# A change to a kernel

A Trainium2 kernel in raw Bass. Each change is traced through the code before it is run; then its result is given, and at the end why.

## The inputs

From the reference program:

~~~python
kernel_name = 'mk_gnn_preln_d1_gnn_r8_3e21d9'
~~~

The reference program's inputs, by name, type and shape:

~~~text
x: float32 [12500, 256]
src: int32 [212500]
dst: int32 [212500]
edge_attr_64: float32 [212500, 64]
edge_weight: float32 [212500]
L0_gnn_w1: float32 [64, 256]
L0_gnn_b1: float32 [256]
L0_gnn_w2: float32 [256, 256]
L0_gnn_b2: float32 [256]
L0_gnn_ln_w: float32 [256]
L0_gnn_ln_b: float32 [256]
L0_gnn_wq: float32 [256, 256]
L0_gnn_bq: float32 [256]
L0_gnn_wk: float32 [256, 256]
L0_gnn_bk: float32 [256]
L0_gnn_wv: float32 [256, 256]
L0_gnn_bv: float32 [256]
L0_gnn_wo: float32 [256, 256]
L0_gnn_bo: float32 [256]
L0_gnn_gate: float32 [1]
~~~

## The kernel

This version passes the check below. Parts that the changes do not touch are left out, as marked.

~~~python
from contextlib import ExitStack
import concourse.bass as bass
from concourse import mybir
F32 = mybir.dt.float32
BF16 = mybir.dt.bfloat16
I16 = mybir.dt.int16
I32 = mybir.dt.int32
ALU = mybir.AluOpType
ACT = mybir.ActivationFunctionType
AX_X = mybir.AxisListType.X
P = 128
N = 12500
E = 212500
H = 256
# ... lines 15 to 40 left out
NB = 9
# ... lines 42 to 47 left out
DEPTH = 8
UNITS = -(-((E + BUCKETS * (UNIT - 1)) // UNIT) // DEPTH) * DEPTH
# ... lines 50 to 53 left out
TAB = 3 * H
# ... lines 55 to 58 left out
LAG = 3
QLAG = 1
# ... lines 61 to 63 left out
QC = 7
QCHUNKS = BUCKETS // QC
QAHEAD = 4
def build(nc, x, src, dst, rbf, weight, w1, b1, w2, b2, ln_w, ln_b, wq, bq, wk, bk, wv, bv, wo, bo, gate, out):
# ... lines 68 to 71 left out
    with ExitStack() as ctx:
        def sb(name, shape, dt, stack=ctx):
            return stack.enter_context(nc.sbuf_tensor(name, shape, dt))
# ... lines 75 to 79 left out
        unit_bucket = sb("unit_bucket", [1, UNITS + 2 * DEPTH], I32)
        prep(nc, sem, x, src, dst, rbf, weight, w1, b1, w2, b2, ln_w, ln_b, wq, bq, wk, bk, wv, bv, wo, bo,
             gate, recs, table, queries, base, ident, iota1, wos, unit_bucket)
        aggr = sb("aggr", [P, BUCKETS + QLAG, H], F32)
        edges(nc, sem, recs, table, queries, ident, iota1, unit_bucket, aggr)
        finish(nc, sem, base, out, ident, wos, aggr)
def prep(nc, sem, x, src, dst, rbf, weight, w1, b1, w2, b2, ln_w, ln_b, wq, bq, wk, bk, wv, bv, wo, bo,
         gate, recs, table, queries, base, ident, iota1, wos, unit_bucket):
    with ExitStack() as st:
        def sb(name, shape, dt=F32):
            return st.enter_context(nc.sbuf_tensor(name, shape, dt))
        def ps(name, shape, dt=F32):
            return st.enter_context(nc.psum_tensor(name, shape, dt))
# ... lines 93 to 109 left out
        both = sb("both", [P, VBUCKETS // 2])
# ... lines 111 to 146 left out
        kvx = sb("kvx", [P, NB, TAB])
        qf = sb("qf", [P, NB, H])
        xnT = sb("xnT", [P, NB, 2, P])
        early = kvx[:].rearrange("p t f -> p (t f)")
# ... lines 151 to 165 left out
        rT_ps = ps("rT_ps", [P, 4 * P])
        hid_ps = [ps(f"hid_ps{h}", [P, 4 * P]) for h in range(2)]
        w_ps = [ps(f"w_ps{k}", [P, 2, H]) for k in range(2)]
        tq_ps = ps("tq_ps", [P, 4 * P])
        kv_ps = ps("kv_ps", [P, 4 * P])
        cs_ps = ps("cs_ps", [P, TMAX])
# ... lines 172 to 202 left out
        def _(sp):
# ... lines 204 to 221 left out
            def load(g, q, turned):
                if turned is not None:
                    sp.wait_ge(s["rbf_turned"], turned)
                of = rbf_v[:, g * GC:(g + 1) * GC, :] if isinstance(g, int) else rbf_v[:, bass.ds(g * GC, GC), :]
# ... lines 226 to 239 left out
        def _(pool):
# ... lines 241 to 266 left out
            for c in range(ZPIECES):
                pool.indirect_dma_start(pieces, bass.IndirectOffsetOnAxis(ap=last_piece[:, c:c + 1], axis=0),
# ... lines 269 to 274 left out
            def scatter(g, k):
# ... lines 276 to 280 left out
                for t in range(LASTC if tail else GC):
                    pool.indirect_dma_start(recs, bass.IndirectOffsetOnAxis(ap=slot_i[:, q, t:t + 1], axis=0),
                                            rows[:, q, t, :], None).then_inc(scattered[q], 16)
                if tail:
                    pool.indirect_dma_start(recs, bass.IndirectOffsetOnAxis(ap=slot_i[0:TAIL, q, LASTC:LASTC + 1], axis=0),
# ... lines 286 to 296 left out
        def _(dve):
# ... lines 298 to 306 left out
            dve.tensor_scalar(cut[:, 0:BUCKETS], ids[:, 0:BUCKETS], -1.0, 0.5, ALU.mult, ALU.add).then_inc(s["bucket_ready"], 1)
# ... lines 308 to 315 left out
            link(dve.tensor_scalar(worth, pair_i, float(PAIR - 1), 1.0, ALU.mult, ALU.add))
            def tally(m, q):
                dve.scalar_tensor_tensor(equal[:, q * CPAD:(q + 1) * CPAD], pair, ids[:, bass.ds(m, 1)], worth, ALU.is_equal, ALU.mult,
                                         accum_out=both[:, bass.ds(m, 1)]).then_inc(s["tallied"], 1)
# ... lines 320 to 336 left out
            dve.tensor_scalar(count[:, VBUCKETS:], count[:, VBUCKETS:], 0.5, None, ALU.mult).then_inc(s["tallied"], 1)
# ... lines 338 to 344 left out
            link(dve.scalar_tensor_tensor(run[:, 0:BUCKETS], units_f[:], float(UNIT), tq_ps[:, 0:BUCKETS], ALU.mult, ALU.add))
            link(dve.tensor_copy(fill_f[:], kv_ps[:, 0:BUCKETS]))
            dve.scalar_tensor_tensor(fill_f[:], units_f[:], float(UNIT), fill_f[:], ALU.mult, ALU.add).then_inc(s["filled_to"], 1)
            dve.wait_ge(s["ends_turned"], 1)
            link(dve.tensor_copy(end_col[:], cs_ps[0:BUCKETS, 0:1]))
            link(dve.tensor_scalar(last_unit[:], end_col[:], float(ZPIECES), -float(ZPIECES), ALU.mult, ALU.add))
            link(dve.tensor_scalar(last_unit[:], last_unit[:], 0.0, None, ALU.max))
            link(dve.tensor_scalar(full_pieces[:], cs_ps[0:BUCKETS, 3 * P:3 * P + 1], 1.0 / ZROWS, -1.0, ALU.mult, ALU.add))
            link(dve.scalar_tensor_tensor(full_pieces[:], last_unit[:], -1.0, full_pieces[:], ALU.mult, ALU.add))
            link(dve.tensor_scalar(piece_f[:], piece[0:BUCKETS, :], full_pieces[:, 0:1], float(UNITS * ZPIECES), ALU.is_le, ALU.mult))
# ... lines 355 to 357 left out
            def compare(b, m, chunk, nth):
# ... lines 359 to 362 left out
                dve.tensor_scalar(eq[:, m, 0:T], bucket[:, c0:c0 + T], ids[:, bass.ds(b, 1)], None, ALU.is_equal).then_inc(s["compared"], 1)
            def count_up(b, m, chunk, nth):
# ... lines 365 to 369 left out
                dve.tensor_tensor_scan(cs_ps[:, 0:T], eq[:, m, 0:T], eq[:, m, 0:T], run[:, bass.ds(b, 1)], ALU.add, ALU.max).then_inc(s["scanned"], 1)
            def settle(b, m, chunk, nth):
# ... lines 372 to 376 left out
                dve.tensor_copy(run[:, bass.ds(b, 1)], cs_ps[:, T - 1:T]).then_inc(s["settled"], 1)
# ... lines 378 to 383 left out
            def row_pick(n):
                if n > 1:
                    dve.wait_ge(s["row_summed"], n - 1)
                for c in range(RB // QB):
                    dve.wait_ge(s["row_ranked"], n * (RB // QB) + c + 1)
                    of = rank_ps[c][:, 0:QB * BUCKETS].rearrange("p (r b) -> p r b", r=QB)
                    dve.tensor_tensor(prod[:, n % 2, c * QB:(c + 1) * QB], eqT[:, n % 2, c * QB:(c + 1) * QB], of, ALU.mult).then_inc(s["row_prod"], 1)
# ... lines 391 to 400 left out
            dve.tensor_scalar(meta[:, :, 2], src_i, 1.0, 1.0, ALU.mult, ALU.add).then_inc(s["meta_ready"], 1)
            dve.wait_ge(s["edges_loaded"], 16 * 4)
            dve.tensor_scalar(meta[:, :, 1], dst_i, 1.0, 1.0, ALU.mult, ALU.add).then_inc(s["meta_ready"], 1)
# ... lines 404 to 414 left out
            for k, of in enumerate((kv_ps, tq_ps)):
                dve.tensor_scalar(unit_bucket[:, LAG + 1 + k * HU:LAG + 1 + (k + 1) * HU], of[0:1, 0:HU], float(BUCKETS - 1), None, ALU.min)
            dve.memset(unit_bucket[:, 0:LAG + 1], 0)
            dve.memset(unit_bucket[:, LAG + 1 + UNITS:], 0).then_inc(s["unit_ready"], 1)
# ... lines 419 to 432 left out
            def normaliser(i, lo, h):
# ... lines 434 to 436 left out
                dve.tensor_tensor(r2[:, h, 0:n], r0[:, h, 0:n], r0[:, h, 0:n], ALU.mult).then_inc(s["small"], 1)
                dve.wait_ge(s["small"], c + 1)
                dve.tensor_tensor(r2[:, h, 0:n], r2[:, h, 0:n], ve[:, h, 0:n], ALU.mult).then_inc(s["small"], 1)
                dve.wait_ge(s["small"], c + 2)
                dve.tensor_scalar(r2[:, h, 0:n], r2[:, h, 0:n], -0.5, 1.5, ALU.mult, ALU.add).then_inc(s["small"], 1)
                dve.wait_ge(s["small"], c + 3)
                dve.tensor_tensor(rs[:, h, 0:n], r0[:, h, 0:n], r2[:, h, 0:n], ALU.mult).then_inc(s["small"], 1)
                dve.wait_ge(s["small"], c + 4)
                dve.scalar_tensor_tensor(nb[:, h, 0:n], mv[:, h, 0:n, 0], -1.0, rs[:, h, 0:n], ALU.mult, ALU.mult).then_inc(s["small"], 1)
# ... lines 446 to 466 left out
            def finish_xn(i, lo, k):
                n = tiles_of(lo - 1)
                if k == 0:
                    dve.wait_ge(s["z_done"], i * NB if lo < BATCHES else BUCKETS)
                    dve.tensor_tensor(hg[:, 0:n], hg[:, 0:n], lnw_b[:].unsqueeze(1).to_broadcast([P, n, H]), ALU.mult).then_inc(s["lnw_done"], 1)
                if k == 2:
# ... lines 473 to 475 left out
                    dve.tensor_tensor(kvx[:, 0:n, 2 * H:3 * H], hg[:, 0:n], lnb_b[:].unsqueeze(1).to_broadcast([P, n, H]), ALU.add).then_inc(s["xn_done"], 1)
            def tables(i, lo, t):
                c = (i - 1) * NB + t
                dve.wait_ge(s["kv_done"], c + 1)
                dve.tensor_tensor(kvx[:, t, 0:2 * H], kv_ps[:, 0:2 * H], bkv_b[:], ALU.add).then_inc(s["kv_out"], 1)
# ... lines 481 to 524 left out
        def _(pe):
# ... lines 526 to 541 left out
            for n in range(P // RB):
                pe.wait_ge(s["row_eq"], n + 1)
                for c in range(RB // QB):
                    if n:
                        pe.wait_ge(s["row_prod"], (n - 1) * (RB // QB) + c + 1)
                    pe.matmul(rank_ps[c][:, 0:QB * BUCKETS], tri_inc[:], eqT[:, n % 2, c * QB:(c + 1) * QB].rearrange("p r b -> p (r b)"),
                              start=True, stop=False, skip_group_check=True)
                    for r in range(QB):
                        p = n * RB + c * QB + r
                        m = pe.matmul(rank_ps[c][:, r * BUCKETS:(r + 1) * BUCKETS], ident[:, p:p + 1].to_broadcast([P, P]), run[:, 0:BUCKETS],
                                      start=False, stop=(r == QB - 1), skip_group_check=True)
                    m.then_inc(s["row_ranked"], 1)
                for r in range(RB):
                    p = n * RB + r
                    m = pe.matmul(cs_ps[:, 2 * P:2 * P + BUCKETS], single[:, P - 1 - p:2 * P - 1 - p], eqT[:, n % 2, r], start=(p == 0), stop=(p == P - 1), skip_group_check=True)
# ... lines 557 to 560 left out
            def turn(g, k, i, final):
# ... lines 562 to 576 left out
            def filters(g, k, j):
# ... lines 578 to 581 left out
                for h in range(2):
                    for c in range(2):
                        m = pe.matmul(w_ps[j % 2][:, h, :], hid[:, k % 2, c, h, j * P:(j + 1) * P], w2s[:, c, :],
                                      start=(h == 0 and c == 0), stop=(c == 1), skip_group_check=True)
                m.then_inc(s["w_done"], 1)
            def node_turn(i, lo, t):
# ... lines 588 to 595 left out
                for k in range(2):
                    m = pe.transpose(tq_ps[:, k * P:(k + 1) * P], kvx[:, t, 2 * H + k * P:2 * H + (k + 1) * P], ident[:])
# ... lines 598 to 612 left out
            turn(0, 0, 0, False)
            turn(1, 1, 0, False)
# ... lines 615 to 617 left out
            def body(i, lo):
                end = lo == BODIES - 1
                for k in range(BODY):
# ... lines 621 to 629 left out
                    if more2:
                        turn(g + 2, k + 2, i, end and k + 2 == BODY - 1)
# ... lines 632 to 643 left out
        def _(act):
            def load_x(batch, lo):
                n = tiles_of(lo)
                if lo < BATCHES - 1:
                    rows_x = x[batch * NB * P:(batch + 1) * NB * P, :] if isinstance(batch, int) else x[bass.ds(batch * (NB * P), NB * P), :]
# ... lines 649 to 656 left out
            def tally(b, q, n):
                if n is not None:
                    act.wait_ge(s["counted"], n)
                act.activation(tallied[:, q * CPAD:(q + 1) * CPAD], bucket[:], ACT.Sign, bias=cut[:, bass.ds(b, 1)],
                               accum_out=above[:, bass.ds(b, 1)]).then_inc(s["counted"], 1)
# ... lines 662 to 668 left out
            act.activation(wkvs[:, :, H:2 * H], wkvs[:, :, H:2 * H], ACT.Copy, scale=gate_b[:, 0:1]).then_inc(s["gated"], 1)
            act.activation(bkv_b[:, H:2 * H], bkv_b[:, H:2 * H], ACT.Copy, scale=gate_b[:, 0:1]).then_inc(s["gated"], 1)
            act.wait_ge(s["meta_ready"], 4)
            def evacuate(g, k):
# ... lines 673 to 675 left out
                act.activation(rT[:, k % 2, :], rT_ps[:], ACT.Copy).then_inc(s["rT_out"], 1)
# ... lines 677 to 683 left out
            def place(g, k, i, lo):
# ... lines 685 to 687 left out
                act.activation(rows[:, q, :, H:REC], meta[:, bass.ds(g * GC, GC), :], ACT.Copy)
                act.activation(slot_i[:, q, :], pos[:, bass.ds(g * GC, GC)], ACT.Copy, bias=-1.0).then_inc(s["placed"], 1)
            def prepare(i, lo, k):
                n = tiles_of(lo)
                if k == 6:
                    act.wait_ge(s["small"], i * 10 + 5)
                    if lo >= 1:
                        act.wait_ge(s["xn_done"], i)
                if k in (6, 7):
                    for t in range(0, 5) if k == 6 else range(5, n):
                        act.activation(hg[:, t, :], xg[:, t, :], ACT.Relu, bias=nb[:, 0, t:t + 1], scale=rs[:, 0, t:t + 1]).then_inc(s["h_done"], 1)
                if k == 12:
                    act.wait_ge(s["base_done"], i + 1)
                    to = base[bass.ds(i * (NB * P), n * P), :].rearrange("(t p) f -> p t f", p=P)
                    act.dma_start(to, xg[:, 0:n, :]).then_inc(s["base_stored"], 16)
                if k == 13 and lo < BATCHES - 1:
                    act.wait_ge(s["base_stored"], i * 16 + 16)
                    load_x(i + 1, lo + 1)
                if k == 14:
                    act.wait_ge(s["small"], i * 10 + 10)
                if k in (14, 15):
                    for t in range(0, 5) if k == 14 else range(5, n):
                        act.activation(hg[:, t, :], hg[:, t, :], ACT.Identity, bias=nb[:, 1, t:t + 1], scale=rs[:, 1, t:t + 1]).then_inc(s["z_done"], 1)
            def store(i, lo):
                n = tiles_of(lo - 1)
                c = i * NB if lo < BATCHES else BUCKETS
                to = bass.ds((i - 1) * (NB * P), n * P)
                act.wait_ge(s["kv_out"], c)
                act.dma_start(table[to, :].rearrange("(t p) f -> p t f", p=P), kvx[:, 0:n, :]).then_inc(s["table_stored"], 16)
            def store_queries(i, lo):
                n = tiles_of(lo - 2)
                to = bass.ds((i - 2) * (NB * P), n * P)
                act.wait_ge(s["q_out"], (i - 1) * NB if lo <= BATCHES else BUCKETS)
                act.dma_start(queries[to, :].rearrange("(t p) f -> p t f", p=P), qf[:, 0:n, :]).then_inc(s["q_stored"], 16)
            evacuate(0, 0)
            silu(0, 0, 0)
            silu(0, 0, 1)
            evacuate(1, 1)
            settled = (0, BUCKETS, 2 * BUCKETS, 2 * BUCKETS + 100, 2 * BUCKETS + 200)
            def body(i, lo):
                end = lo == BODIES - 1
                for c, (begun, _) in enumerate(CHUNKS):
                    if lo == begun and c == 0:
                        act.wait_ge(s["first_placed"], 1)
                    elif lo == begun:
                        act.wait_ge(s["settled"], settled[c])
                for k in range(BODY):
                    g = i * BODY + k
                    t = TILE_SLOTS.index(k) if 1 <= lo <= BATCHES and k in TILE_SLOTS[:tiles_of(lo - 1)] else None
                    more, more2 = not (end and k + 1 >= BODY), not (end and k + 2 >= BODY)
                    if more:
                        silu(g + 1, k + 1, 0)
                    place(g, k, i, lo)
                    if more:
                        silu(g + 1, k + 1, 1)
                    if more2:
                        evacuate(g + 2, k + 2)
                    if t is not None:
                        act.wait_ge(s["xnt_ps"], (i - 1) * NB + t + 1)
                        act.activation(xnT[:, t].rearrange("p k e -> p (k e)"), tq_ps[:, 0:H], ACT.Copy).then_inc(s["xnt_sb"], 1)
                    if lo < BATCHES:
                        prepare(i, lo, k)
                    if k == BODY - 1 and 1 <= lo <= BATCHES:
                        store(i, lo)
                    if k == 4 and 2 <= lo <= BATCHES + 1:
                        store_queries(i, lo)
            bodies(act, body)
            act.wait_ge(s["base_stored"], 16 * BATCHES)
            act.wait_ge(s["table_stored"], 16 * BATCHES)
            act.wait_ge(s["q_stored"], 16 * BATCHES)
def edges(nc, sem, recs, table, queries, ident, iota1, unit_bucket, aggr):
    with ExitStack() as st:
        def sb(name, shape, dt=F32):
            return st.enter_context(nc.sbuf_tensor(name, shape, dt))
        def ps(name, shape, dt=F32):
            return st.enter_context(nc.psum_tensor(name, shape, dt))
        rec = sb("urec", [P, DEPTH, 2, REC])
        dst_i = sb("udst", [P, DEPTH, 2], I32)
        zeros_bf = sb("uzeros_bf", [P, H], BF16)
        kvx = sb("ukvx", [P, DEPTH, 2, TAB])
        iota_bf = sb("uiota_bf", [P, P], BF16)
        ohb = sb("uonehot_bf", [P, DEPTH, 2, P], BF16)
# ... lines 770 to 783 stand in the diff
            "qk_done", "phys_done", "scored", "weighted", "max_done", "exp_ready", "recip_done", "share_ready",
            "av_done", "ag_waited", "ag_done", "kept", "q_waited")}
        rec_in = [sem(f"u_rec_in{k}") for k in range(DEPTH)]
# ... lines 787 to 793 stand in the diff
        def bank(number):
            return ag_ps[:, bass.ds(nc.s_assert_within(number & (BANKS - 1), 0, BANKS - 1, skip_runtime_bounds_check_because="the mask leaves no more"), 1), 0:H].rearrange("p a f -> p (a f)")
        def turns(eng, body, asking=None):
            for k in range(DEPTH):
                body(k, k, 0, True, False)
            begin = 1
            if asking is not None:
                with eng.Fori(1, ASKING) as i:
                    for k in range(DEPTH):
                        asking(i, k)
                        body(i * DEPTH + k, k, i, False, False)
                begin = ASKING
                asking(ASKING, None)
            with eng.Fori(begin, TURNS - 1) as i:
                for k in range(DEPTH):
                    body(i * DEPTH + k, k, i, False, False)
            for k in range(DEPTH):
                body((TURNS - 1) * DEPTH + k, k, TURNS - 1, False, True)
        def ahead(fn, n, u, k, i, first, last):
            if not (last and k + n >= DEPTH):
                fn(u + n, (k + n) % DEPTH, i + (k + n) // DEPTH, first and k + n < DEPTH)
        def behind(fn, n, u, k, i, first):
            if not (first and k < n):
                fn(u - n, (k - n) % DEPTH, i - (k < n), first)
        block = st.enter_context(nc.Block())
        @block.sync
        def _(sp):
            sp.dma_start(aggr[:, QLAG:QLAG + QC, :], q_v[:, 0:QC, :]).then_inc(q_in, 16)
            def ask(i, k):
                if k == 0:
                    sp.wait_ge(q_in, i * 16 + 32)
                    sp.dma_start(aggr[:, bass.ds(i * QC + (QLAG + QAHEAD * QC), QC), :], q_v[:, bass.ds(i * QC + QAHEAD * QC, QC), :]).then_inc(q_in, 16)
            def unit(u, k, i, first, last):
                if not first:
                    sp.wait_ge(s["phys_done"], u - (DEPTH - 1))
                    sp.wait_ge(s["weighted"], u - (DEPTH - 1))
                    sp.wait_ge(s["cut_ready"], u - (DEPTH - 1))
                sp.dma_start(rec[:, k], rec_v[u] if isinstance(u, int) else rec_v[bass.ds(u, 1)].rearrange("a p j f -> p (a j) f")).then_inc(rec_in[k], 16)
                if first and k == DEPTH - 1:
                    sp.wait_ge(q_in, 16)
                    sp.dma_start(aggr[:, QLAG + QC:QLAG + QAHEAD * QC, :], q_v[:, QC:QAHEAD * QC, :]).then_inc(q_in, 16)
                    sp.wait_ge(q_in, 32)
                    sp.dma_start(aggr[:, QLAG + QAHEAD * QC:QLAG + (QAHEAD + 1) * QC, :], q_v[:, QAHEAD * QC:(QAHEAD + 1) * QC, :]).then_inc(q_in, 16)
            turns(sp, unit, ask)
        @block.gpsimd
        def _(pool):
            def gather(u, k, i, first):
                if first:
                    pool.wait_ge(s["blank"], u + 1)
                else:
                    pool.wait_ge(s["ag_done"], u - (DEPTH - 1))
                pool.wait_ge(s["dst_ready"], u + 1)
                pool.sem_inc(s["dst_waited"], 1)
                for j in range(2):
                    pool.indirect_dma_start(kvx[:, k, j, :], None, table,
                                            bass.IndirectOffsetOnAxis(ap=dst_i[:, k, j:j + 1], axis=0),
                                            bounds_check=NPAD - 1, oob_is_err=False).then_inc(kvx_in[k], 16)
            for k in range(GATHER_AHEAD):
                gather(k, k, 0, True)
            def unit(u, k, i, first, last):
                ahead(gather, GATHER_AHEAD, u, k, i, first, last)
            turns(pool, unit)
        @block.scalar
        def _(act):
            def destinations(u, k, i, first):
                act.wait_ge(rec_in[k], i * 16 + 16)
# ... lines 860 to 868 stand in the diff
                    act.wait_ge(s["ag_done"], u - (DEPTH - 1))
                for j in range(2):
                    m = act.activation(ohc[:, k, j, :], ohb[:, k, j, :], ACT.Copy, scale=rec[:, k, j, R_CUT:R_CUT + 1])
                m.then_inc(s["cut_ready"], 1)
            def share(u, k, i, first):
                act.wait_ge(s["recip_done"], u + 1)
                for j in range(2):
                    m = act.activation(oh[:, k, j, :], ohb[:, k, j, :], ACT.Copy, scale=rc[:, k % 2, j:j + 1])
                m.then_inc(s["share_ready"], 1)
            def exponent(u, k, i, first):
                q = k % 2
                act.wait_ge(s["max_done"], u + 1)
                if not (first and k < 2):
                    act.wait_ge(s["av_done"], u - 1)
                for j in range(2):
                    m = act.activation(ex[:, q, j, :], sc[:, q, j, :], ACT.Exp, bias=mx[:, q, j:j + 1], accum_out=sm[:, q, j:j + 1])
                m.then_inc(s["exp_ready"], 1)
            def keep(u, b):
                if isinstance(u, int) and u == 0:
                    act.wait_ge(s["zeroed"], 2)
                else:
                    act.wait_ge(s["ag_done"], u)
                    act.wait_ge(s["kept"], u)
                act.activation(aggr[:, bass.ds(b, 1), :].rearrange("p a f -> p (a f)"), bank(b + (BANKS - 1)), ACT.Copy).then_inc(s["kept"], 1)
            for k in range(GATHER_AHEAD):
                destinations(k, k, 0, True)
# ... lines 895 to 901 stand in the diff
                        unit_bucket[0:1, 1:DEPTH + 1] if first else unit_bucket[0:1, bass.ds(u + 1, DEPTH)],
# ... lines 903 to 909 stand in the diff
                if not (first and k < LAG):
                    keep(u - LAG, bucket_of[k])
            turns(act, unit)
            share(UNITS - 2, DEPTH - 2, TURNS - 1, False)
            share(UNITS - 1, DEPTH - 1, TURNS - 1, False)
            _, rest = nc.values_load_multi_w_load_instructions(unit_bucket[0:1, UNITS + 1:UNITS + 1 + DEPTH], engines=[mybir.EngineType.Activation], min_val=0, max_val=BUCKETS - 1,
                        skip_runtime_bounds_check_because="the table was clamped to the last bucket where it was written")
            for n in range(LAG):
                keep(UNITS - LAG + n, rest[n])
            act.wait_ge(s["ag_done"], UNITS)
            act.activation(aggr[:, QLAG + BUCKETS - 1, :], ag_ps[:, (BUCKETS - 1) % BANKS, 0:H], ACT.Copy).then_inc(s["kept"], 1)
        @block.tensor
        def _(pe):
            def turn(u, k, i, first):
                pe.wait_ge(s["onehot_ready"], u + 1)
# ... lines 925 to 938 stand in the diff
                    pe.wait_ge(s["zeroed"], 2)
                elif not (isinstance(u, int) and u < 3):
                    pe.wait_ge(s["kept"], u - 2)
                pe.wait_ge(s["cut_ready"], u + 1)
                pe.wait_ge(s["phys_done"], u + 1)
                pe.sem_inc(s["ag_waited"], 1)
                pe.matmul(ag_ps[:, 0, 0:H] if former is None else bank(former + 1), zeros_bf[:, 0:P], zeros_bf[:], start=True, stop=True, skip_group_check=True)
                to = bank(b)
                for j in range(2):
                    pe.matmul(to, ohc[:, k, j, :], kvx[:, k, j, 2 * H:3 * H], start=False, stop=False, skip_group_check=True)
                pe.wait_ge(s["av_done"], u + 1)
                pe.wait_ge(s["share_ready"], u + 1)
                for j in range(2):
                    m = pe.matmul(to, oh[:, k, j, :], kvx[:, k, j, H:2 * H], start=False, stop=(j == 1), skip_group_check=True)
                m.then_inc(s["ag_done"], 1)
            for k in range(TURN_AHEAD):
# ... lines 955 to 972 stand in the diff
                if k == DEPTH - 2:
                    pe.wait_ge(q_in, i * 16 + 32)
                    pe.sem_inc(s["q_waited"], 1)
                elif k is None:
                    pe.wait_ge(q_in, ASKING * 16 + 32)
                    pe.sem_inc(s["q_waited"], 1)
            turns(pe, unit, asked)
            _, rest = nc.values_load_multi_w_load_instructions(unit_bucket[0:1, UNITS:UNITS + DEPTH], engines=[mybir.EngineType.PE], min_val=0, max_val=BUCKETS - 1,
                        skip_runtime_bounds_check_because="the table was clamped to the last bucket where it was written")
            for n in range(LAG):
                aggregate(UNITS - LAG + n, DEPTH - LAG + n, rest[n], rest[n + 1], False)
        @block.vector
        def _(dve):
            def select(u, k, i, first):
                dve.wait_ge(rec_in[k], i * 16 + 16)
                if not first:
                    dve.wait_ge(s["cut_ready"], u - (DEPTH - 1))
                    dve.wait_ge(s["share_ready"], u - (DEPTH - 1))
                    dve.wait_ge(s["turned"], u - (DEPTH - 1))
                for j in range(2):
                    m = dve.tensor_scalar(ohb[:, k, j, :], iota_bf[:], rec[:, k, j, R_LOC:R_LOC + 1], None, ALU.is_equal)
                m.then_inc(s["onehot_ready"], 1)
            def query_key(u, k, i, first):
# ... lines 996 to 1002 stand in the diff
                q = k % 2
                dve.wait_ge(s["qk_done"], u + 1)
                if not (first and k < 2):
                    dve.wait_ge(s["exp_ready"], u - 1)
                dve.tensor_reduce(sc[:, q], kvx[:, k, :, 0:H].rearrange("p j (h d) -> p j h d", h=NH), AX_X, ALU.add).then_inc(s["scored"], 1)
            def weigh(u, k, i, first):
                q = k % 2
                dve.wait_ge(s["scored"], u + 1)
                dve.scalar_tensor_tensor(sc[:, q], sc[:, q], float(HD) ** -0.5, rec[:, k, :, R_CUT:R_CUT + 1].to_broadcast([P, 2, NH]), ALU.mult, ALU.mult).then_inc(s["weighted"], 1)
            def maximum(u, k, i, first):
                q = k % 2
                dve.wait_ge(s["weighted"], u + 1)
                dve.tensor_reduce(mx[:, q], sc[:, q], AX_X, ALU.max, negate=True).then_inc(s["max_done"], 1)
            def invert(u, k, i, first):
                q = k % 2
                dve.wait_ge(s["exp_ready"], u + 1)
                if not (first and k < 2):
                    dve.wait_ge(s["share_ready"], u - 1)
                dve.reciprocal(rc[:, q], sm[:, q]).then_inc(s["recip_done"], 1)
            def attend(u, k, i, first):
                q = k % 2
                dve.wait_ge(s["exp_ready"], u + 1)
                dve.tensor_tensor(kvx[:, k, :, H:2 * H].rearrange("p j (h d) -> p j h d", h=NH),
                                  kvx[:, k, :, H:2 * H].rearrange("p j (h d) -> p j h d", h=NH),
                                  ex[:, q].unsqueeze(3).to_broadcast([P, 2, NH, HD]), ALU.mult).then_inc(s["av_done"], 1)
            dve.tensor_copy(ident_bf[:], ident[:]).then_inc(s["narrow"], 1)
            dve.tensor_copy(iota_bf[:], iota1[:]).then_inc(s["narrow"], 1)
            for k in range(GATHER_AHEAD):
                dve.memset(kvx[:, k], 0.0).then_inc(s["blank"], 1)
            dve.wait_ge(s["narrow"], 2)
            for k in range(SELECT_AHEAD):
                select(k, k, 0, True)
            dve.memset(zeros_bf[:], 0.0).then_inc(s["zeroed"], 1)
            dve.memset(ag_ps[:], 0.0).then_inc(s["zeroed"], 1)
            for k in range(GATHER_AHEAD, DEPTH):
                dve.memset(kvx[:, k], 0.0).then_inc(s["blank"], 1)
            def unit(u, k, i, first, last):
                query_key(u, k, i, first)
                physical(u, k, i, first)
                ahead(select, SELECT_AHEAD, u, k, i, first, last)
                score(u, k, i, first)
                behind(invert, 1, u, k, i, first)
                weigh(u, k, i, first)
                maximum(u, k, i, first)
                behind(attend, 1, u, k, i, first)
            turns(dve, unit)
            U = UNITS
            before = (U - 1, DEPTH - 1, TURNS - 1, False)
            invert(*before)
            attend(*before)
def finish(nc, sem, base, out, ident, wos, aggr):
    with ExitStack() as st:
        def sb(name, shape, dt=F32):
            return st.enter_context(nc.sbuf_tensor(name, shape, dt))
        def ps(name, shape, dt=F32):
            return st.enter_context(nc.psum_tensor(name, shape, dt))
        ag = sb("fag", [P, 2, NG, H])
        agT = sb("fagT", [P, 2, 2, P])
        bs = sb("fbase", [P, 2, NG, H])
        ot = sb("fout", [P, 2, NG, H])
        t_ps = [ps(f"ft_ps{k}", [P, 4, P]) for k in range(2)]
        o_ps = [ps(f"fo_ps{k}", [P, 512]) for k in range(2)]
        s = {n: sem("f_" + n) for n in ("copied", "turned", "turned_out", "projected", "summed")}
        base_in = [sem(f"f_base_in{k}") for k in range(2)]
        stored = [sem(f"f_stored{k}") for k in range(2)]
        base_v = base.rearrange("(g t p) f -> g p t f", t=NG, p=P)
        out_v = out[0:(NGROUPS - 1) * NG * P, :].rearrange("(g t p) f -> g p t f", t=NG, p=P)
        PAIRS = NGROUPS // 2
        block = st.enter_context(nc.Block())
        def pairs(eng, body):
            for q in range(2):
                body(q, q, 0, True, False)
            with eng.Fori(1, PAIRS - 1) as i:
                for q in range(2):
                    body(i * 2 + q, q, i, False, False)
            for q in range(2):
                body(NGROUPS - 2 + q, q, PAIRS - 1, False, True)
        @block.sync
        def _(sp):
            def store(g, q):
                sp.wait_ge(s["summed"], g * NG + NG)
                to = out_v[g] if isinstance(g, int) else out_v[bass.ds(g, 1)].rearrange("a p t f -> p (a t) f")
                sp.dma_start(to, ot[:, q]).then_inc(stored[q], 16)
            def group(g, q, i, first, last):
                if not first:
                    store(g - 2, q)
                of = base_v[g] if isinstance(g, int) else base_v[bass.ds(g, 1)].rearrange("a p t f -> p (a t) f")
# ... lines 1090 to 1099 left out
        def _(act):
            def group(g, q, i, first, last):
                for t in range(NG):
# ... lines 1103 to 1106 left out
                    act.activation(agT[:, b], t_ps[b][:, 0:2, :], ACT.Copy).then_inc(s["turned_out"], 1)
            pairs(act, group)
        @block.tensor
        def _(pe):
# ... lines 1111 to 1119 left out
            def group(g, q, i, first, last):
                if first and q == 0:
                    transposed(0, 0, 0, True)
                for t in range(NG):
# ... lines 1124 to 1126 left out
                    elif not (last and q == 1):
# ... lines 1128 to 1136 left out
        def _(dve):
            def copy(g, q, first):
                if not first:
                    dve.wait_ge(s["turned"], g * NG - NG)
                of = aggr[:, QLAG + g * NG:QLAG + (g + 1) * NG, :] if isinstance(g, int) else aggr[:, bass.ds(g * NG + QLAG, NG), :]
                dve.tensor_copy(ag[:, q], of).then_inc(s["copied"], 1)
            def group(g, q, i, first, last):
                if first and q == 0:
                    copy(0, 0, True)
                if not (last and q == 1):
# ... lines 1147 to 1173 left out
~~~

## The check

Each version is built for the chip and then run in the instruction-level simulator with its race detector on. The run must end, and the outputs must be finite and agree with the reference within bounds. A version can fail by a data race, a semaphore race, a deadlock, NaN or inf, wrong values, a read of memory that it has not written, or a refusal by the build. The simulator fills memory that was never written with NaN and refuses most reads of bytes that still belong to an earlier tile.

## Change 1, to the kernel above

~~~diff
--- before.py
+++ after.py
@@ -770,14 +770,14 @@
         ident_bf = sb("uident_bf", [P, P], BF16)
         oh = sb("uonehot", [P, DEPTH, 2, P])
         ohc = sb("uonehot_cut", [P, DEPTH, 2, P])
-        ohT = sb("uonehotT", [P, 2, 2, P])
+        ohT = sb("uonehotT", [P, 4, 2, P])
         sc = sb("uscores", [P, 2, 2, NH])
         mx = sb("umax", [P, 2, 2])
         ex = sb("uexp", [P, 2, 2, NH])
         sm = sb("usum", [P, 2, 2])
         rc = sb("urecip", [P, 2, 2])
-        turn_ps = [ps(f"turn_ps{k}", [P, 4, P], BF16) for k in range(2)]
-        q_ps = [ps(f"uq_ps{k}", [P, 2, H]) for k in range(2)]
+        turn_ps = ps("turn_ps", [P, 2, 4, P], BF16)
+        q_ps = [ps(f"uq_ps{k}", [P, 2, H]) for k in range(3)]
         ag_ps = ps("ag_ps", [P, BANKS, 512])
         s = {n: sem("u_" + n) for n in (
             "zeroed", "narrow", "blank", "dst_ready", "dst_waited", "onehot_ready", "cut_ready", "turned", "ohT_ready", "qe_done",
@@ -787,7 +787,7 @@
         q_in = sem("u_q_in")
         kvx_in = [sem(f"u_kvx_in{k}") for k in range(DEPTH)]
         TURNS = UNITS // DEPTH
-        GATHER_AHEAD, SELECT_AHEAD, TURN_AHEAD = 5, 4, 2
+        GATHER_AHEAD, SELECT_AHEAD, TURN_AHEAD, CUT_AHEAD, ASK_AHEAD = 5, 4, 3, 2, 2
         rec_v = recs.rearrange("(u p j) f -> u p j f", p=P, j=2)
         q_v = queries.rearrange("(b p) f -> p b f", p=P)
         ASKING = QCHUNKS - QAHEAD
@@ -860,9 +860,9 @@
                 act.activation(dst_i[:, k, :], rec[:, k, :, R_DST], ACT.Copy, bias=-1.0).then_inc(s["dst_ready"], 1)
             def evacuate(u, k, i, first):
                 act.wait_ge(s["turned"], u + 1)
-                if not (first and k < 2):
-                    act.wait_ge(s["qe_done"], u - 1)
-                act.activation(ohT[:, k % 2], turn_ps[k % 2][:, 0:2, :], ACT.Copy).then_inc(s["ohT_ready"], 1)
+                if not (first and k < 4):
+                    act.wait_ge(s["qe_done"], u - 3)
+                act.activation(ohT[:, k % 4], turn_ps[:, k % 2, 0:2, :], ACT.Copy).then_inc(s["ohT_ready"], 1)
             def cut_off(u, k, i, first):
                 act.wait_ge(s["onehot_ready"], u + 1)
                 if not first:
@@ -895,7 +895,8 @@
             bucket_of = [None] * DEPTH
             for k in range(TURN_AHEAD):
                 evacuate(k, k, 0, True)
-                cut_off(k, k, 0, True)
+                if k < CUT_AHEAD:
+                    cut_off(k, k, 0, True)
             def unit(u, k, i, first, last):
                 if k == 0:
                     _, bucket_of[:] = nc.values_load_multi_w_load_instructions(
@@ -903,7 +904,7 @@
                         engines=[mybir.EngineType.Activation], min_val=0, max_val=BUCKETS - 1,
                         skip_runtime_bounds_check_because="the table was clamped to the last bucket where it was written")
                 ahead(evacuate, TURN_AHEAD, u, k, i, first, last)
-                ahead(cut_off, TURN_AHEAD, u, k, i, first, last)
+                ahead(cut_off, CUT_AHEAD, u, k, i, first, last)
                 ahead(destinations, GATHER_AHEAD, u, k, i, first, last)
                 behind(share, 2, u, k, i, first)
                 exponent(u, k, i, first)
@@ -925,14 +926,14 @@
                 if not (first and k < 2):
                     pe.wait_ge(s["ohT_ready"], u - 1)
                 for j in range(2):
-                    m = pe.transpose(turn_ps[k % 2][:, j, :], ohb[:, k, j, :], ident_bf[:])
+                    m = pe.transpose(turn_ps[:, k % 2, j, :], ohb[:, k, j, :], ident_bf[:])
                 m.then_inc(s["turned"], 1)
             def query(u, k, b, first):
                 pe.wait_ge(s["ohT_ready"], u + 1)
-                if not (first and k < 2):
-                    pe.wait_ge(s["qk_done"], u - 1)
+                if not (first and k < 3):
+                    pe.wait_ge(s["qk_done"], u + 1 - (2 if k < 2 else 5 if k == 2 else 3))
                 for j in range(2):
-                    m = pe.matmul(q_ps[k % 2][:, j, :], ohT[:, k % 2, j, :], aggr[:, bass.ds(b + QLAG, 1), :].rearrange("p a f -> p (a f)"), start=(j == 0), stop=True, skip_group_check=True)
+                    m = pe.matmul(q_ps[k % 3][:, j, :], ohT[:, k % 4, j, :], aggr[:, bass.ds(b + QLAG, 1), :].rearrange("p a f -> p (a f)"), start=(j == 0), stop=True, skip_group_check=True)
                 m.then_inc(s["qe_done"], 1)
             def aggregate(u, k, former, b, begin):
                 if isinstance(u, int) and u == 0:
@@ -955,18 +956,20 @@
                 turn(k, k, 0, True)
             pe.wait_ge(q_in, 16)
             query(0, 0, 0, True)
-            near = [None] * (DEPTH + LAG + 2)
+            near = [None] * (DEPTH + LAG + 1 + ASK_AHEAD)
             def unit(u, k, i, first, last):
                 ahead(turn, TURN_AHEAD, u, k, i, first, last)
                 if k == 0:
                     _, near[:] = nc.values_load_multi_w_load_instructions(
-                        unit_bucket[0:1, 0:DEPTH + LAG + 2] if first else unit_bucket[0:1, bass.ds(u, DEPTH + LAG + 2)],
+                        unit_bucket[0:1, 0:DEPTH + LAG + 1 + ASK_AHEAD] if first else unit_bucket[0:1, bass.ds(u, DEPTH + LAG + 1 + ASK_AHEAD)],
                         engines=[mybir.EngineType.PE], min_val=0, max_val=BUCKETS - 1,
                         skip_runtime_bounds_check_because="the table was clamped to the last bucket where it was written")
-                if first and k == QC - 1:
+                if first and k == 0:
+                    query(1, 1, near[LAG + 2], True)
+                if first and k == QC - ASK_AHEAD:
                     pe.wait_ge(q_in, 32)
-                if not (last and k + 1 >= DEPTH):
-                    query(u + 1, (k + 1) % DEPTH, near[k + LAG + 2], first and k + 1 < DEPTH)
+                if not (last and k + ASK_AHEAD >= DEPTH):
+                    query(u + ASK_AHEAD, (k + ASK_AHEAD) % DEPTH, near[k + LAG + 1 + ASK_AHEAD], first and k + ASK_AHEAD < DEPTH)
                 if not (first and k < LAG):
                     aggregate(u - LAG, (k - LAG) % DEPTH, None if first and k == LAG else near[k], near[k + 1], first)
             def asked(i, k):
@@ -996,7 +999,7 @@
                 q = k % 2
                 dve.wait_ge(s["qe_done"], u + 1)
                 dve.wait_ge(kvx_in[k], i * 32 + 32)
-                dve.tensor_tensor(kvx[:, k, :, 0:H], q_ps[q][:], kvx[:, k, :, 0:H], ALU.mult).then_inc(s["qk_done"], 1)
+                dve.tensor_tensor(kvx[:, k, :, 0:H], q_ps[k % 3][:], kvx[:, k, :, 0:H], ALU.mult).then_inc(s["qk_done"], 1)
             def physical(u, k, i, first):
                 dve.tensor_tensor(kvx[:, k, :, 2 * H:3 * H], rec[:, k, :, 0:H], kvx[:, k, :, 2 * H:3 * H], ALU.mult).then_inc(s["phys_done"], 1)
             def score(u, k, i, first):
~~~

### Trace

1. The hunks in order.
- Allocations: `ohT` grows from 2 to 4 slots in SBUF. `turn_ps` goes from two PSUM tensors `[P, 4, P]` BF16 to one `[P, 2, 4, P]`. `q_ps` goes from 2 to 3 tensors.
- Constants: `TURN_AHEAD` 2 to 3, new `CUT_AHEAD = 2`, `ASK_AHEAD = 2`.
- `evacuate` (ScalarE): waits `qe_done >= u - 3`, writes `ohT[:, k % 4]`, reads `turn_ps[:, k % 2, 0:2, :]`.
- ScalarE prologue and loop: three `evacuate` ahead, `cut_off` stays two ahead.
- `turn` (TensorE): writes `turn_ps[:, k % 2, j, :]`; waits unchanged.
- `query` (TensorE): new `qk_done` count, writes `q_ps[k % 3]`, reads `ohT[:, k % 4]`.
- TensorE `unit`: `near` has 14 entries, an extra `query(1, ...)`, the `q_in >= 32` wait at `k == 5`, queries two ahead.
- `query_key` (VectorE): reads `q_ps[k % 3]`.

2. PSUM space. Old `turn_ps[k]` is 4·128·2 = 1024 bytes per partition, one tensor per slot. New `turn_ps` is 2·4·128·2 = 2048 bytes. Each `q_ps` is 2·256·4 = 2048 bytes. With a bank per tensor, the old count outside `ag_ps` is 2 + 2 = 4 banks and the new count is 1 + 3 = 4 banks. `BANKS` is left out. The bank count does not grow. SBUF grows by 2·2·128·4 = 2048 bytes per partition; the total cannot be formed from the printed lines.

3. Where the two `turn_ps` slots lie. Slot 0 is bytes 0 to 1023 of the tensor and slot 1 is bytes 1024 to 2047. The transposes write bytes 0 to 511 (slot 0) and 1024 to 1535 (slot 1), on all 128 partitions. A tensor of 2048 bytes that starts on a bank boundary is exactly one bank, so both slots share it. The allocator's placement is not printed; with 2048-byte `q_ps` tensors and `[P, BANKS, 512]` needing whole banks beside it, a start on a boundary is the placement the shapes imply. The Trainium skill, page "PSUM — Partial Sum Buffer", states that two engines touching one bank and quadrant at once collide even at disjoint columns, and that guards must go by bank, not by address.

4. Question: is the TensorE write of one slot ordered against the ScalarE read of the other? The printed waits of `turn` are `pe.wait_ge(s["onehot_ready"], u + 1)` and `pe.wait_ge(s["ohT_ready"], u - 1)`, the second skipped for `first and k < 2`. `evacuate` waits on `s["turned"], u + 1` and increments `ohT_ready` on the copy.
- `turn(0)` writes slot 0, `turned` becomes 1. `evacuate(0)` waits `turned >= 1` and reads slot 0.
- `turn(1)` has `first and k < 2`, so it waits only on `onehot_ready >= 2`. That count comes from VectorE `select(1)`, which in the prologue waits on `rec_in[1]` and depends on nothing `evacuate(0)` does. So `turn(1)` writes slot 1 with no order against the read of slot 0. `evacuate(0)` in turn needs only `turned >= 1`, not 2.
- `turn(2)` waits `ohT_ready >= 1`: `evacuate(0)` is complete, `evacuate(1)` is not covered. It writes slot 0 while ScalarE may read slot 1.
- Middle trip, `turn(11)`, issued at unit 8: it waits `ohT_ready >= 10`, covering `evacuate(9)`. The latest earlier `query` is `query(9)`, waiting `ohT_ready >= 10` as well. The preceding `aggregate(4)` waits `cut_ready >= 5` and `share_ready >= 5`; `share(4)` is issued at ScalarE unit 6, and `evacuate(10)` only at ScalarE unit 7. Nothing covers `evacuate(10)`.
No printed wait separates a TensorE write from a ScalarE read in this bank, and the gap opens at the second transpose pair. In the old code the two slots were separate tensors, so these waits had only to guard reuse of one slot.

5. Byte reuse of a `turn_ps` slot. `turn(u)` overwrites what `evacuate(u - 2)` read; `ohT_ready >= u - 1` means evacuations 0 to u − 2 are complete. The bytes themselves are guarded.

6. `ohT` with 4 slots. DEPTH = 8 divides by 4, so `k % 4` equals `u % 4`. `evacuate(u)` overwrites what `query(u - 4)` read; `qe_done >= u - 3` counts queries 0 to u − 4. For u = 4 that is 1, query 0. The skip `first and k < 4` covers units 0 to 3, which are first writes. `query(u)` reads after `ohT_ready >= u + 1`. Both directions hold.

7. `q_ps[k % 3]`. For k = 0..7 the banks are 0,1,2,0,1,2,0,1. The previous user of k = 0 is k = 6 (2 back), of k = 1 is k = 7 (2 back), of k = 2 is k = 5 (5 back), otherwise 3 back. The wait `qk_done >= u + 1 - distance` matches: u = 8 needs 7, unit 6 done; u = 10 needs 6, unit 5 done; u = 3 needs 1, unit 0 done. Each `q_ps` is its own bank, and `query_key(u)` waits `qe_done >= u + 1`. Queries are issued in order 0, 1, 2, 3, so the count is in step.

8. Progress. TensorE prologue `turn(0..2)` needs `onehot_ready >= 3`; VectorE issues `select(0..3)` first. `turn(u + 3)` needs `select(u + 3)`, issued at VectorE unit u − 1 after `query_key(u - 1)`, whose query TensorE issued at unit u − 3. `turn(u + 3)` needs `evacuate(u + 1)`, ScalarE unit u − 2. `evacuate(u + 3)` needs `query(u - 1)`, issued at TensorE unit u − 3. `query(u + 2)` needs at most `query_key(u)`, which needs `query(u)` and `gather(u)`; the gather waits `ag_done >= u - 7`, aggregate u − 8, issued at unit u − 5. VectorE reaches unit u after `attend(u - 2)` and `invert(u - 2)`, which need `exponent(u - 2)` at ScalarE unit u − 2, behind `evacuate(u + 1)`, whose turn TensorE has already issued. Every dependency points backward; no cycle appears.

9. Indices into `unit_bucket`. Unit v's bucket sits at `LAG + 1 + v`. `near[k + LAG + 1 + ASK_AHEAD]` is entry u + 6 = 4 + (u + 2), correct; `near[LAG + 2]` is entry 5, unit 1. The largest index is 7 + 6 = 13 of 14. The last load ends at UNITS − 8 + 14 = UNITS + 6, inside UNITS + 16.

10. Query rows in `aggr`. Unit 7 can be in bucket 7, the second chunk; it is now queried at k = 5, right after the wait `q_in >= 32` at `QC - ASK_AHEAD = 5`. Later chunks: `q_in >= 32` covers buckets below 28, and `asked` waits for another 7 buckets at k = 6 of each trip from i = 1 to `ASKING - 1`, and once more before trip `ASKING`. At i = 1 queries reach unit 17 at most. How fast buckets advance depends on data not printed; the shift is one unit. Querying earlier also moves the read further ahead of `keep`, which writes `aggr` later.

11. Weighing. Counts, indices and slot reuse close in steps 5 to 10, and the bank count does not grow. The fault left is step 4: both `turn_ps` slots share one bank, and `turn(1)` writes it unordered against the read in `evacuate(0)`, with the same pattern on every unit after. The missing order is structural and is met in the prologue of `edges`. The forecast is a PSUM bank conflict reported as a data race; a pass would require the detector to judge this pair by bytes alone.

Verdict before the run: it fails with a data race (chance of passing: 17 in 100).

### Result

The version failed with a data race.

~~~text
PsumBankConflict: PSUM bank conflict (core 0): Activation READ(turn_ps) and the earlier PE WRITE(turn_ps) both use PSUM bank 0, partitions 0-31, and nothing orders them: the earlier instruction is PE instruction #5880 and engine Activation is only synchronized with PE instructions through #5878.
Prior Instruction I-21432 :  PE Matmult out=[dt.bfloat16@turn_ps_set+640:[[1024, 128], [1, 128]]] in=[dt.bfloat16@uident_bf_set:[[128, 128], [1, 128]], dt.bfloat16@uonehot_bf_set+384:[[2048, 128], [1, 128]]] start_tensor_calc=True stop_tensor_calc=True is_transpose=True tile_size=(128, 128) tile_position=(0, 0)  update:S[u_turned]++1
Current Instruction I-20486 : ACT Activation wait:S[u_turned]>=1 out=[dt.float32@uonehotT_set:[[1024, 128], [1, 256]]] in=[dt.bfloat16@turn_ps_set:[[1024, 128], [1, 256]], 0, 1, 0] func=ActivationFunctionType.Copy  update:S[u_ohT_ready]++1
~~~

## Trying a fix

Step 4 found this: PE #5880, at `turn_ps_set+640`, is the j = 1 transpose of `turn(1)`, while Activation's `S[u_turned]>=1` in `evacuate(0)` covers PE only through #5878. The shared bank needs each `turn` to wait for the preceding `evacuate`; splitting it would cost another bank.

~~~diff
--- before.py
+++ after.py
@@ -924,6 +924,6 @@
             def turn(u, k, i, first):
                 pe.wait_ge(s["onehot_ready"], u + 1)
-                if not (first and k < 2):
-                    pe.wait_ge(s["ohT_ready"], u - 1)
+                if not (first and k == 0):
+                    pe.wait_ge(s["ohT_ready"], u)
                 for j in range(2):
                     m = pe.transpose(turn_ps[:, k % 2, j, :], ohb[:, k, j, :], ident_bf[:])
~~~

`turn(u)` now follows `evacuate(u - 1)`, and `evacuate(u)` already follows `turn(u)`, so writes and reads of the bank alternate. The new risk is deadlock: `turn(u + 3)` needs `evacuate(u + 2)` from ScalarE unit u - 1, whose predecessors need TensorE only through unit u - 3; the prologue also closes. No space is added. A hidden second fault, in query rows or left-out lines, remains possible but less likely. Chance of passing: 88 in 100.

The patched version passed the check.

The pass confirms that `pe.wait_ge(s["ohT_ready"], u)` orders the shared bank and that no second fault showed; the patched version was not run on a chip. The patch cures the fault and gives up overlap between the two slots. The forecast's "TensorE only through unit u - 3" is false: `evacuate(u + 2)` waits for `turn(u + 2)`, from unit u - 1, still earlier. Two separate `turn_ps` tensors, each in a bank of its own, would also mend it, if `BANKS`, left out, leaves room.

## Why change 1 failed

The rule comes from the Trainium skill, "PSUM — Partial Sum Buffer": two engines on one bank and quadrant at once collide even at disjoint columns. A chip would be harmed if the two accesses overlap: error status 1004 and mostly wrong reads (not run).

Before the change the slots were separate tensors, likely in separate banks (placement not printed), so a wait that guarded reuse of one slot was enough.

The trace in hindsight. Steps 3 and 4 decided it, naming the pair that the message reports.

The counts in step 4 recount correctly. One sentence there is too wide: "No printed wait separates a TensorE write from a ScalarE read in this bank". The waits `turned >= u + 1` and `ohT_ready >= u - 1` do order the write and the read of the same slot; only the write of one slot against the read of the other is unordered.

Step 3 inferred the bank boundary from shapes; the message puts both accesses in bank 0. Step 11's doubt is settled: the detector judges this pair, two engines in one PSUM bank, by bank and partitions, not by bytes. Step 2 assumed a bank per tensor with `BANKS` left out; the build accepted the change. Step 10 rested on bucket progress that is not printed.

To carry over. When double-buffered PSUM slots are merged into one tensor, compute their byte offsets. If they share a 2 KiB bank and a 32-partition quadrant, an access to one slot must also be ordered against another engine's access to the other slot, first trips included. Here these are a TensorE write and a ScalarE read.
